# A change to a kernel

A Trainium2 kernel in raw Bass. Each change is traced through the code before it is run; then its result is given, and at the end why.

## The inputs

From the reference program:

~~~python
kernel_name = 'mk_seq_preln_d2_jaxref_r4_a28b4e'
~~~

The reference program's inputs, by name, type and shape:

~~~text
L0_attn_x: float32 [8, 512, 256]
L0_attn_Wqkv: float32 [768, 256]
L0_attn_bqkv: float32 [768]
L0_attn_Wproj: float32 [256, 256]
L0_attn_bproj: float32 [256]
L0_ffn_gate_w: float32 [256, 8]
L0_ffn_w1: float32 [8, 256, 1024]
L0_ffn_b1: float32 [8, 1024]
L0_ffn_w2: float32 [8, 1024, 256]
L0_ffn_b2: float32 [8, 256]
L1_attn_W_Q: float32 [16, 256, 1]
L1_attn_W_K: float32 [16, 256, 1]
L1_attn_W_V: float32 [16, 256, 64]
L1_attn_W_O: float32 [256, 64, 16]
L1_attn_ln1_w: float32 [256]
L1_attn_ln1_b: float32 [256]
L1_attn_ln2_w: float32 [256]
L1_attn_ln2_b: float32 [256]
L1_attn_W1: float32 [256, 1024]
L1_attn_b1: float32 [1024]
L1_attn_W2: float32 [1024, 256]
L1_attn_b2: float32 [256]
L1_ffn_router_w: float32 [256, 64]
L1_ffn_router_b: float32 [64]
L1_ffn_w1: float32 [64, 256, 64]
L1_ffn_b1: float32 [64, 64]
L1_ffn_w2: float32 [64, 64, 256]
L1_ffn_b2: float32 [64, 256]
L1_ffn_sw1: float32 [2, 256, 512]
L1_ffn_sb1: float32 [2, 512]
L1_ffn_sw2: float32 [2, 512, 256]
L1_ffn_sb2: float32 [2, 256]
~~~

## The kernel

This version passes the check below. Parts that the changes do not touch are left out, as marked.

~~~python
from contextlib import ExitStack
import numpy as np
import concourse.bass as bass
from concourse import mybir
F32 = mybir.dt.float32
F32R = mybir.dt.float32r
BF16 = mybir.dt.bfloat16
I32 = mybir.dt.int32
U32 = mybir.dt.uint32
ALU = mybir.AluOpType
ACT = mybir.ActivationFunctionType
AX = mybir.AxisListType
P = 128
B, S, D = 8, 512, 256
TOKENS = B * S
NT = TOKENS // P
TB = S // P
KC = D // P
# ... lines 19 to 21 left out
SLOT = 64
# ... lines 23 to 25 left out
        self.sem = ctx.enter_context(nc.semaphore(name))
        self.name, self.per_turn, self.base, self.n = name, per_turn, base, 0
    def tick(self, amount=1):
        self.n += amount
        return amount
    def at(self, count, turn=None):
        return (0 if turn is None else turn * self.per_turn) + (self.base + count)
    def close(self):
        assert self.per_turn in (0, self.n), (self.name, self.n)
def rsqrt_seed(dve, step, turn, guess, var):
    dve.tensor_scalar(guess.bitcast(I32), var.bitcast(I32), 1, None, ALU.logical_shift_right).then_inc(step.sem, step.tick())
    dve.wait_ge(step.sem, step.at(step.n, turn))
    dve.tensor_scalar(guess.bitcast(I32), guess.bitcast(I32), -1.0, float(0x5F3759DF), ALU.mult, ALU.add).then_inc(step.sem,
            step.tick())
    dve.wait_ge(step.sem, step.at(step.n, turn))
def rsqrt_refine(pool, step, turn, guess, half, tmp, three_halves):
    for _ in range(3):
# ... lines 43 to 50 left out
def attention0_phase(nc, g, t):
    W3 = 3 * D
    with ExitStack() as ctx:
        def sb(name, shape, dt=F32):
            return ctx.enter_context(nc.sbuf_tensor("a0_" + name, shape, dt))
        def ps(name, shape=(P, 512), dt=F32):
            return ctx.enter_context(nc.psum_tensor("a0_" + name, list(shape), dt))
        def sig(name, per_turn=0):
            return Signal(ctx, nc, "a0_" + name, per_turn)
        w_hi, w_lo = sb("w_hi", [P, KC, W3], F32R), sb("w_lo", [P, KC, W3], F32R)
# ... lines 61 to 70 left out
        stats, mv = sb("stats", [P, NT, 6]), sb("mv", [P, NT, 2])
        var, rstd, newton, half, ones = (sb(n_, [P, NT]) for n_ in ("var", "rstd", "newton", "half", "ones"))
# ... lines 73 to 75 left out
        turned = sb("turned", [P, 2, H0, DH0])
# ... lines 77 to 83 left out
        top = sb("top", [P, TB, 2])
# ... lines 85 to 101 left out
        for what, r, _ in ORDER:
# ... lines 103 to 108 left out
        stat_step, seeded, refined = sig("stat_step"), sig("seeded"), sig("refined")
# ... lines 110 to 157 left out
        def _(sp):
# ... lines 159 to 171 left out
        def _(pool):
# ... lines 173 to 184 left out
            def prepare():
                pool.wait_ge(w_split.sem, w_split.at(SPLITS))
                add_bias(0)
                stack(0, 0, range(TB // 2))
                pool.wait_ge(stat_step.sem, stat_step.at(PREPARED))
                pool.memset(newton[:, :], 0.0).then_inc(turn_step.sem, turn_step.tick(turn_step.per_turn - turn_step.n))
                pool.memset(half[:, :], 0.0).then_inc(stacked.sem, stacked.tick(stacked.per_turn - stacked.n))
                add_bias(1)
# ... lines 193 to 200 left out
        def _(dve):
# ... lines 202 to 239 left out
            def norm(s):
# ... lines 241 to 258 left out
            def prepare():
                norm(0)
                low_parts(0)
                for n in range(TB):
                    biased(0, 0, n)
                norm(1)
                free = att[:, :, :, :].rearrange("p (a q) h d -> p a q h d", a=2)
                for n in range(TB // 2, TB):
                    dve.wait_ge(qkv_taken.sem, qkv_taken.at(2 * n + 1, 0))
                    stack_tile(dve, n, 0, free[:, 0], free[:, 1], stat_step, stat_step, None)
                assert stat_step.n == PREPARED
# ... lines 270 to 315 left out
        def _(act):
# ... lines 317 to 346 left out
        def _(pe):
# ... lines 348 to 359 left out
            def project(s, n):
# ... lines 361 to 364 left out
                parts = [((xnT_hi[:, c, n * P:(n + 1) * P], xnT_lo[:, c, n * P:(n + 1) * P]), c) for c in range(KC)]
# ... lines 366 to 370 left out
            def prepare():
                pe.wait_ge(w_split.sem, w_split.at(SPLITS + 4))
                transpose_tokens(0)
                for n in range(TB):
                    project(0, n)
                pe.wait_ge(qkv_taken.sem, qkv_taken.at(2 * TB, 0))
            def body(s, m, more, after):
# ... lines 378 to 381 left out
                for what, r, step in ORDER:
                    if (what, r) in NUMBER:
# ... lines 384 to 390 left out
                        for n in range(TB):
                            j = int(what[1]) if what[0] == "k" else 0
                            src = k_stack[m][:, n, r, SLOT * j:SLOT * (j + 2)] if what[0] == "k" else \
# ... lines 394 to 444 left out
                for c in range(KC):
                    for n in range(TB):
                        src = att[:, n, :, :].rearrange("p h d -> p (h d)")[:, c * P:(c + 1) * P]
# ... lines 448 to 462 left out
ST = SLOT_TOKENS // P
# ... lines 464 to 466 left out
def route0_phase(nc, g, t):
    with ExitStack() as ctx:
        def sb(name, shape, dt=F32):
            return ctx.enter_context(nc.sbuf_tensor("r0_" + name, shape, dt))
        def sig(name, per_turn=0, base=0):
            return Signal(ctx, nc, "r0_" + name, per_turn, base)
# ... lines 473 to 476 left out
        stats, mv = sb("stats", [P, NT, 6]), sb("mv", [P, NT, 2])
        var, rstd, newton, half, three_halves = (sb(n_, [P, NT]) for n_ in ("var", "rstd", "newton", "half", "three_halves"))
# ... lines 479 to 482 left out
        logits = sb("logits", [P, NT, E0])
# ... lines 484 to 486 left out
        first = sb("first", [P, NT])
# ... lines 488 to 490 left out
        upto, base, one8 = sb("upto", [P, E0]), sb("base", [P, E0]), sb("one8", [P, E0])
        row_f, over = sb("row_f", [P, NT]), sb("over", [1, MAPPED])
# ... lines 493 to 496 left out
        loaded, split = sig("loaded"), sig("split")
# ... lines 498 to 500 left out
        logits_done, logits_taken = sig("logits_done", 2), sig("logits_taken", 2)
        route_step, picked, ranked, rows_ready = sig("route_step"), sig("picked"), sig("ranked"), sig("rows_ready")
        exp_step = sig("exp_step")
# ... lines 504 to 506 left out
        def _(sp):
# ... lines 508 to 515 left out
        def _(pool):
# ... lines 517 to 535 left out
        def _(dve):
# ... lines 537 to 610 left out
            src, k, hop = both[0], 1, 1
            while hop < NT:
# ... lines 613 to 617 left out
                src, k, hop = dst, k + 1, hop * 2
# ... lines 619 to 673 left out
        def _(act):
# ... lines 675 to 687 left out
        def _(pe):
# ... lines 689 to 713 left out
def experts0_phase(nc, g, t):
    with ExitStack() as ctx:
        def sb(name, shape, dt=F32):
            return ctx.enter_context(nc.sbuf_tensor("e0_" + name, shape, dt))
        def sig(name, per_turn=0, base=0):
            return Signal(ctx, nc, "e0_" + name, per_turn, base)
# ... lines 720 to 722 left out
        b1, b2 = [sb(f"b1_{k}", [P, FC0]) for k in range(2)], [sb(f"b2_{k}", [P, D]) for k in range(2)]
# ... lines 724 to 730 left out
        y_ps = [ctx.enter_context(nc.psum_tensor(f"e0_y_ps{n}", [P, 512], F32)) for n in range(ST)]
# ... lines 732 to 742 left out
        stored = [sig(f"stored{k}", 16, 16) for k in range(2)]
# ... lines 744 to 767 left out
        def _(sp):
# ... lines 769 to 782 left out
        def _(pool):
# ... lines 784 to 802 left out
        def _(dve):
# ... lines 804 to 846 left out
        def _(act):
# ... lines 848 to 871 left out
        def _(pe):
# ... lines 873 to 906 left out
HC = HD1 // P
# ... lines 908 to 910 left out
def attention1_phase(nc, g, t):
    with ExitStack() as ctx:
        def sb(name, shape, dt=F32):
            return ctx.enter_context(nc.sbuf_tensor("a1_" + name, shape, dt))
        def ps(name):
            return ctx.enter_context(nc.psum_tensor("a1_" + name, [P, S], F32))
        def sig(name, per_turn=0, base=0):
            return Signal(ctx, nc, "a1_" + name, per_turn, base)
        QUAD = 32
        ROWS = QUAD + H1
        parts = lambda name, shape: [sb(f"{name}_{part}", shape, F32R) for part in ("hi", "lo")]
        wqk, wv, wo = parts("wqk", [P, KC, 2, ROWS]), parts("wv", [P, KC, HD1]), parts("wo", [P, HC, D])
        w1, w2 = parts("w1", [P, KC, F1]), parts("w2", [P, FC1, D])
        select = sb("select", [P, 2, HC, P], F32R)
# ... lines 925 to 931 left out
        stats, mv = sb("stats", [P, NT, 6]), sb("mv", [P, NT, 2])
        var, inverse, newton, half, three_halves = (sb(n_, [P, 2, NT]) for n_ in ("var", "inverse", "newton", "half", "three_halves"))
        rstd, twice = inverse[:, 0, :], inverse[:, 1, :]
# ... lines 935 to 943 left out
        run, den = sb("run", [P, S]), sb("den", [ROWS, S])
# ... lines 945 to 956 left out
        loaded, piece_hi, split = sig("loaded"), sig("piece_hi"), sig("split")
        staged = [sig(f"staged{k}") for k in range(3)]
        stat_step, seeded, refined = sig("stat_step"), sig("seeded"), sig("refined")
# ... lines 960 to 964 left out
        weighted_ready, scanned, turned = sig("weighted_ready", 2 * HC), sig("scanned", 2 * HC), sig("turned", 2 * HC)
# ... lines 966 to 981 left out
        BIG = ((wqk, "wqk", KC, 2 * ROWS), (wv, "wv", KC, HD1), (select, "select1", 2 * HC, P), (wo, "wo", HC, D),
# ... lines 983 to 993 left out
        def _(sp):
# ... lines 995 to 1001 left out
            for m, (_, name, c, n) in enumerate(BIG):
                if m >= 3:
                    sp.wait_ge(split.sem, split.at(m - 2))
                src = t[name].rearrange("q c p f -> p (q c) f") if name == "select1" else t[name].rearrange("(c p) n -> p c n", p=P)
# ... lines 1006 to 1012 left out
        def _(pool):
# ... lines 1014 to 1023 left out
            def refine(s):
                pool.wait_ge(seeded2.sem, seeded2.at(3, s))
                refined2.n = 0
                rsqrt_refine(pool, refined2, s, rstd2[:, :], half2[:, :], newton2[:, :], three_halves[:, 0, 0:TB])
# ... lines 1028 to 1057 left out
        def _(dve):
# ... lines 1059 to 1071 left out
            def low_weights(pieces):
                for m in pieces:
                    _, _, c, n = BIG[m]
# ... lines 1075 to 1113 left out
            def front(s, m, at):
# ... lines 1115 to 1119 left out
                if at in ("low0", "low1"):
                    c = int(at[3])
                    dve.wait_ge(yF_hi.sem, yF_hi.at(c + 1, s))
                    dve.tensor_tensor(front_T[m][1][:, c, :], yT[:, c, :], front_T[m][0][:, c, :],
                                      ALU.subtract).then_inc(yF_lo.sem, yF_lo.tick())
                if at == "keys":
                    dve.wait_ge(trig_ready.sem, trig_ready.at(1, s))
                    dve.tensor_tensor_scan(run[0:ROWS, :], ones[0:ROWS, :].broadcast_to([ROWS, S]), trig[:, 1, :], 0.0,
                                           ALU.mult, ALU.add).then_inc(front_step.sem, front_step.tick())
                    dve.tensor_copy(k_rows[m][0:ROWS, :], trig[:, 1, :]).then_inc(rows_k.sem, rows_k.tick())
                    dve.wait_ge(front_step.sem, front_step.at(1, s))
                    dve.tensor_tensor(run[0:ROWS, :], trig[:, 0, :], run[0:ROWS, :], ALU.mult).then_inc(den_in.sem,
                            den_in.tick())
                    dve.wait_ge(rows_k.sem, rows_k.at(1, s))
                    dve.tensor_tensor(k_rows[m][2 * QUAD:2 * QUAD + ROWS, :], trig[:, 1, :], k_rows[m][0:ROWS, :],
                                      ALU.subtract).then_inc(rows_k.sem, rows_k.tick())
                if at == "queries":
# ... lines 1137 to 1142 left out
                    dve.tensor_tensor(den[:, :], trig[:, 0, :], den[:, :], ALU.mult).then_inc(front_step.sem, front_step.tick())
# ... lines 1144 to 1146 left out
                    dve.tensor_tensor(q_rows[m][2 * QUAD:2 * QUAD + ROWS, :], den[:, :], q_rows[m][0:ROWS, :],
                                      ALU.subtract).then_inc(rows_q.sem, rows_q.tick())
            def back(s, at):
                if at == "mix":
                    back_step.n = seeded2.n = 0
                    dve.wait_ge(wo_done.sem, wo_done.at(HC, s))
                    for n in range(TB):
                        dve.scalar_tensor_tensor(out=mixed[:, n, :], in0=g.x[:, s * TB + n, :], scalar=token(rstd, s, n),
                                                 in1=tile_of(wo_ps, n),
                                                 op0=ALU.mult, op1=ALU.add).then_inc(mixed_ready.sem, mixed_ready.tick())
# ... lines 1157 to 1166 left out
                    dve.tensor_scalar(half2[:, :], var2[:, :], 0.5, None, ALU.mult).then_inc(seeded2.sem, seeded2.tick())
                    rsqrt_seed(dve, seeded2, s, rstd2[:, :], var2[:, :])
                if at == "norm":
                    dve.wait_ge(refined2.sem, refined2.at(12, s))
                    for n in range(TB):
                        dve.tensor_scalar(zn[:, n, :], mixed[:, n, :], mv2[:, n, 0:1], rstd2[:, n:n + 1], ALU.subtract,
                                          ALU.mult).then_inc(znB.sem, znB.tick())
                if at == "low":
                    for c in range(KC):
                        dve.wait_ge(yB_hi.sem, yB_hi.at(c + 1, s))
                        dve.tensor_tensor(back_T[1][:, c, :], yT[:, c, :], back_T[0][:, c, :],
                                          ALU.subtract).then_inc(yB_lo.sem, yB_lo.tick())
# ... lines 1179 to 1186 left out
            def body(s, m, more_back, more_front):
                for c in range(HC):
# ... lines 1189 to 1193 left out
                    for j in range(2):
                        dve.tensor_tensor(weighted[:, ring, j, :], values[ring][:, :], kq_ps[j][:, :],
                                          ALU.mult).then_inc(weighted_ready.sem, weighted_ready.tick())
                    for j in range(2):
                        dve.wait_ge(weighted_ready.sem, weighted_ready.at(2 * c + j + 1, s))
                        dve.tensor_tensor_scan(running[j][:, :], ones[:, :].broadcast_to([P, S]), weighted[:, ring, j, :],
                                               0.0, ALU.mult, ALU.add).then_inc(scanned.sem, scanned.tick())
                    dve.wait_ge(q_done.sem, q_done.at(c + 1, s))
                    for j in range(2):
                        dve.wait_ge(scanned.sem, scanned.at(2 * c + j + 1, s))
                        dve.tensor_tensor(weighted[:, ring, j, :], running[j][:, :], kq_ps[j][:, :],
                                          ALU.mult).then_inc(turned.sem, turned.tick())
# ... lines 1206 to 1209 left out
                    if more_front and c in FRONT:
                        if more_back and FRONT[c] == "norm":
# ... lines 1212 to 1218 left out
            def first():
                for at in ("norm", "low0", "low1", "keys", "queries"):
                    front(0, 0, at)
            def tail():
                for at in ("norm", "low", "add"):
                    back(B - 1, at)
            turns(dve, first, body, tail)
        @block.scalar
        def _(act):
            for m, (w, _, c, n) in enumerate(BIG):
                act.wait_ge(staged[m % 3].sem, staged[m % 3].at(16 * (m // 3 + 1)))
                act.activation(select[:, :, :, :].rearrange("p q c f -> p (q c) f") if w is select else part_of(m, 0),
                               raw(m, c, n), ACT.Copy).then_inc(piece_hi.sem, piece_hi.tick())
            act.wait_ge(split.sem, split.at(len(BIG)))
            def channels(s, c, ps_, done, full, high, dst, scale, shift):
# ... lines 1234 to 1237 left out
                act.activation(dst[0][:, c, :], yT[:, c, :], ACT.Copy).then_inc(high.sem, high.tick())
            def front(s, m, at):
                if at in ("turn0", "turn1"):
# ... lines 1241 to 1250 left out
            def hidden_chunk(s, c):
# ... lines 1252 to 1259 left out
                act.activation(hidden_parts[:, c % 2, 0, :], hidden[c % 2][:, :], ACT.Copy).then_inc(hid_hi.sem, hid_hi.tick())
            def value_chunk(s, c):
# ... lines 1262 to 1264 left out
                act.activation(values[c % 2][:, :], v_ps[:, :], ACT.Copy).then_inc(v_taken.sem, v_taken.tick())
            FRONT = {1: "turn0", 2: "turn1", 4: "angles"}
            def body(s, m, more_back, more_front):
                value_chunk(s, 0)
                for c in range(HC):
# ... lines 1270 to 1282 left out
                    act.activation(head_parts[:, c % 2, 0, :], heads[c % 2][:, :], ACT.Copy).then_inc(heads_hi.sem,
# ... lines 1284 to 1286 left out
            def first():
                for at in ("turn0", "turn1", "angles"):
# ... lines 1289 to 1294 left out
            turns(act, first, body, tail)
        @block.tensor
        def _(pe):
            pe.wait_ge(split.sem, split.at(len(BIG)))
            TERMS = ((0, 0), (0, 1), (1, 0))
            def product(out, pairs):
                ops = [(l[a], r[b]) for l, r in pairs for a, b in TERMS]
                for m, (l, r) in enumerate(ops):
                    last = pe.matmul(out, l, r, start=(m == 0), stop=(m == len(ops) - 1))
                return last
            def tiles_product(banks, left, right, c, chunks, opening):
                for bank in banks if c == 0 else ():
                    pe.matmul(bank[:, :], opening[:, :], b2_rows[:, :, :].rearrange("p k d -> p (k d)"), start=True, stop=False)
                for n in range(TB):
                    for m, (a, b) in enumerate(TERMS):
# ... lines 1310 to 1312 left out
            def turn_tokens(ps_, c):
                for n in range(TB):
                    last = pe.transpose(ps_[:, n * P:(n + 1) * P], zn[:, n, c * P:(c + 1) * P], g.ident[:, :])
# ... lines 1316 to 1319 left out
            def front(s, m, at):
                if at == "turn0":
                    pe.wait_ge(znF.sem, znF.at(TB, s))
                    turn_tokens(v_ps, 0).then_inc(trF.sem, trF.tick())
                if at == "turn1":
# ... lines 1325 to 1358 left out
            def spread(rows, c):
                for j in range(2):
                    last = pe.matmul(kq_ps[j][:, :], select[:, j, c, :], rows[:, :], start=True, stop=True)
                return last
            FRONT = {1: "turn0", 2: "turn1", 4: "angles", 5: "denominator"}
            def body(s, m, more_back, more_front):
                pe.wait_ge(rows_q.sem, rows_q.at(2, s))
                value(s, m, 0)
                for c in range(HC):
                    if c:
                        pe.wait_ge(turned.sem, turned.at(2 * c, s))
                    spread(k_rows[m], c).then_inc(k_done.sem, k_done.tick())
# ... lines 1371 to 1378 left out
                    spread(q_rows[m], c).then_inc(q_done.sem, q_done.tick())
# ... lines 1380 to 1401 left out
            def first():
                for at in ("turn0", "turn1", "angles", "denominator"):
# ... lines 1404 to 1407 left out
                for c in range(FC1):
                    up(B - 1, c)
                    if c:
                        down(B - 1, c - 1)
                down(B - 1, FC1 - 1)
            turns(pe, first, body, tail)
E1, TOPK1, F1E = 64, 8, 64
ROUTED = E1 * F1E // P
SHARED = 2 * 512 // P
CH = ROUTED + SHARED
FAR = -3.0e38
def experts1_phase(nc, g, t, out):
    with ExitStack() as ctx:
        def sb(name, shape, dt=F32):
            return ctx.enter_context(nc.sbuf_tensor("e1_" + name, shape, dt))
        def ps(name):
            return ctx.enter_context(nc.psum_tensor("e1_" + name, [P, 512], F32))
        def sig(name, per_turn=0, base=0):
# ... lines 1426 to 1469 stand in the diff
        for m in range(CH * P // PIECE):
            for k in range(KC):
                PIECES.append((w1, k * CH * P + m * PIECE, t["w1_all"][k * P:(k + 1) * P, m * PIECE:(m + 1) * PIECE]))
            for q in range(2):
                at, rows = (2 * m + q) * PIECE, PIECE // D * P
                PIECES.append((w2, at, t["w2_all"][(2 * m + q) * rows:(2 * m + q + 1) * rows,
                                                   :].rearrange("(c p) d -> p c d", p=P)))
        def stage(k, src):
            return STAGES[k] if len(src.shape) == 2 else STAGES[k].rearrange("p (c d) -> p c d", d=D)
        def turns(engine, prepare, body):
            prepare(0, None)
            body(0, True, True)
            with engine.Fori(0, B - 2) as i:
                body(i + 1, True, False)
            body(B - 1, False, False)
        @block.sync
        def _(sp):
            def load_tokens(i):
                sp.dma_start(x_next[:, :, :], t["x3"][bass.ds(i, 1), :, :,
                                                      :].rearrange("o p n d -> p (o n) d")).then_inc(x_loaded.sem, x_loaded.tick(16))
# ... lines 1490 to 1515 stand in the diff
            turns(sp, lambda *_: None, body)
            sp.wait_ge(stored.sem, stored.at(B * 16))
# ... lines 1518 to 1547 stand in the diff
                dve.wait_ge(staged[m % 2].sem, staged[m % 2].at(16 * (m // 2 + 1)))
                dve.tensor_copy(piece[0], STAGES[m % 2]).then_inc(w_hi.sem, w_hi.tick())
                dve.wait_ge(w_hi.sem, w_hi.at(w_hi.n))
                dve.tensor_tensor(piece[1], STAGES[m % 2], piece[0], ALU.subtract).then_inc(w_ready.sem, w_ready.tick())
            def prepare(i, at):
# ... lines 1553 to 1559 stand in the diff
                if when("seed"):
                    dve.wait_ge(prep.sem, prep.at(prep.n, i))
                    dve.tensor_copy(half[:, 0:1], stats[:, 0, 0:1]).then_inc(prep.sem, prep.tick())
                    for n in range(TB):
                        dve.bn_aggr(mv[:, n, :], stats[:, n, :]).then_inc(prep.sem, prep.tick())
# ... lines 1565 to 1579 stand in the diff
                    dve.wait_ge(prep.sem, prep.at(prep.n, i))
                    dve.tensor_copy(g.scratch[:, 0:1], logits[:, 0, 0:1])
                    for n in range(TB):
                        dve.max(top8[:, n, :], logits[:, n, :]).then_inc(prep.sem, prep.tick())
                    dve.wait_ge(prep.sem, prep.at(prep.n, i))
                    dve.tensor_tensor(expd[:, :, :], logits[:, :, :], top8[:, :, 0:1].broadcast_to([P, TB, E1]),
                                      ALU.subtract).then_inc(exp_step.sem, 1)
                if when("keep"):
                    for n in range(TB):
                        dve.match_replace(kept[:, n, :], top8[:, n, :], logits[:, n, :], FAR).then_inc(prep.sem, prep.tick())
                    dve.wait_ge(exp_step.sem, exp_step.at(2, i))
                    dve.wait_ge(prep.sem, prep.at(prep.n, i))
                    dve.tensor_scalar(kept[:, :, :], kept[:, :, :], FAR, None, ALU.is_le).then_inc(prep.sem, prep.tick())
                    dve.wait_ge(prep.sem, prep.at(prep.n, i))
                    dve.tensor_tensor(kept[:, :, :], kept[:, :, :], expd[:, :, :], ALU.mult).then_inc(prep.sem, prep.tick())
                    dve.wait_ge(prep.sem, prep.at(prep.n, i))
                    dve.reduce_sum(total[:, :], kept[:, :, :], AX.X).then_inc(prep.sem, prep.tick())
                    dve.wait_ge(prep.sem, prep.at(prep.n, i))
                    dve.reciprocal(total[:, :], total[:, :]).then_inc(prep.sem, prep.tick())
# ... lines 1599 to 1620 stand in the diff
                                      ALU.subtract).then_inc(h_lo.sem, h_lo.tick())
                    if more and c in STEPS:
# ... lines 1623 to 1642 stand in the diff
                        prepare(i, at)
            turns(dve, first_preparation, body)
        @block.scalar
        def _(act):
            act.wait_ge(w_ready.sem, w_ready.at(AHEAD))
            def prepare(i, at):
                def when(name):
# ... lines 1650 to 1668 stand in the diff
                    if c >= 2:
                        act.wait_ge(h_lo.sem, h_lo.at(c - 1, i))
                    act.activation(h[:, c % 2, :], h_ps[c % 2][:, :], ACT.Silu, bias=b1[:, c:c + 1]).then_inc(h_ready.sem,
                            h_ready.tick())
                silu(0)
                for c in range(CH):
                    if c + 1 < CH:
                        silu(c + 1)
                    if c < ROUTED:
                        act.wait_ge(scaled.sem, scaled.at(c + 1, i))
                    else:
                        act.wait_ge(h_ready.sem, h_ready.at(c + 1, i))
                    if c >= 2:
                        act.wait_ge(down_done.sem, down_done.at(c - 1, i))
# ... lines 1683 to 1691 stand in the diff
            turns(act, prepare, body)
        @block.tensor
        def _(pe):
            pe.wait_ge(w_ready.sem, w_ready.at(AHEAD))
            TERMS = ((0, 0), (0, 1), (1, 0))
            def prepare(i, at):
                def when(name):
                    return at is None or at == name
                for k in range(KC):
                    if when(f"turn{k}"):
                        pe.wait_ge(normed.sem, normed.at(TB, i))
                        if k:
# ... lines 1704 to 1722 stand in the diff
                def up(c):
                    if first and c % 8 == 0:
                        pe.wait_ge(w_ready.sem, w_ready.at(AHEAD + GROUP * (c // 8) + 2))
                    if c >= 2:
                        pe.wait_ge(h_ready.sem, h_ready.at(c - 1, i))
                    ops = [(w1[a][:, k, c * P:(c + 1) * P], yT[b][:, k, :]) for k in range(KC) for a, b in TERMS]
# ... lines 1729 to 1750 stand in the diff
                            last = pe.matmul(y_ps[n][:, 0:D], h_parts[c % 2][a][:, n * P:(n + 1) * P], w2[b][:, c, :],
                                             start=False, stop=(c == CH - 1 and m == 2))
                        if c == CH - 1:
                            last.then_inc(y_done.sem, y_done.tick())
                    if c < CH - 1:
# ... lines 1756 to 1767 stand in the diff
            turns(pe, prepare, body)
class Globals:
    pass
def build(nc, t, out):
    with ExitStack() as ctx:
        g = Globals()
        g.ident = ctx.enter_context(nc.sbuf_tensor("ident_f32", [P, P], F32))
        g.three_halves = ctx.enter_context(nc.sbuf_tensor("three_halves", [P, TB], F32))
        g.scratch = ctx.enter_context(nc.sbuf_tensor("scratch", [P, 16], F32))
        t["x3"] = nc.dram_tensor("x3", [B, P, TB, D], F32, kind="Internal").ap()
        t["sorted_x"] = nc.dram_tensor("sorted_x", [MAPPED * SLOT_TOKENS, D], F32, kind="Internal").ap()
        t["sorted_y"] = nc.dram_tensor("sorted_y", [MAPPED * SLOT_TOKENS, D], F32, kind="Internal").ap()
        with ExitStack() as room:
            g.x = room.enter_context(nc.sbuf_tensor("x", [P, NT, D], F32))
            attention0_phase(nc, g, t)
            g.row = [room.enter_context(nc.sbuf_tensor(f"row{k}", [P, NT], I32)) for k in range(2)]
            g.share = [room.enter_context(nc.sbuf_tensor(f"share{k}", [P, NT], F32)) for k in range(2)]
            g.slot_expert = room.enter_context(nc.sbuf_tensor("slot_expert", [1, MAPPED], I32))
            with ExitStack() as normed:
                g.y = normed.enter_context(nc.sbuf_tensor("y0", [P, NT, D], F32))
                g.zeros = normed.enter_context(nc.sbuf_tensor("zeros", [P, 8 * D], F32))
# ... lines 1789 to 1792 left out
def layouts(a):
# ... lines 1794 to 1808 left out
    out["ident"] = np.eye(P, dtype=np.float32)
# ... lines 1810 to 1818 left out
    for q, name in enumerate(("L1_attn_W_Q", "L1_attn_W_K")):
# ... lines 1820 to 1829 left out
    select = np.zeros((2, HC, P, P), np.float32)
    for c in range(HC):
        for f in range(P):
            for j in range(2):
                for part in range(2):
                    select[j, c, (2 * part + j) * 32 + 2 * c + f // DH1, f] = 1.0
    out["select1"] = select
    out["router1"], out["router_b1"], out["b2_all"], out["sb2"] = a["L1_ffn_router_w"], a["L1_ffn_router_b"], a["L1_ffn_b2"], a["L1_ffn_sb2"]
# ... lines 1838 to 1841 left out
    out["owner"] = np.tile(np.eye(E1, dtype=np.float32), (2, 1))
    return {k: np.ascontiguousarray(v_) for k, v_ in out.items()}
def kernel(**inputs):
# ... lines 1845 to 1850 left out
    for name, value in layouts({k: _np.asarray(v_) for k, v_ in inputs.items()}).items():
        arrays["in_" + name] = value
        t[name] = nc.dram_tensor("in_" + name, list(value.shape), _mybir.dt.from_np(value.dtype), kind="ExternalInput").ap()
    out = nc.dram_tensor("out_0", [B, S, D], F32, kind="ExternalOutput").ap()
    build(nc, t, out)
    return _run(nc, [arrays], core_ids=[0]).results[0]["out_0"]
~~~

## The check

Each version is built for the chip and then run in the instruction-level simulator with its race detector on. The run must end, and the outputs must be finite and agree with the reference within bounds. A version can fail by a data race, a semaphore race, a deadlock, NaN or inf, wrong values, a read of memory that it has not written, or a refusal by the build. The simulator fills memory that was never written with NaN and refuses most reads of bytes that still belong to an earlier tile. The race detector takes semaphore waits and drains, with what follows from them, as order. Queue order serves between TensorE's matmuls and transposes, except in the row-tile case below; on another engine it does not order a compute instruction's write after an earlier compute instruction's read, whatever the distance. It also counts as data races, when nothing orders them, two engines on one PSUM bank and 32-partition quadrant, reads included; two matmuls from different row tiles of one tiling mode into one bank and quadrant; and two Pool instructions in which different Q7 cores both read or both write the same 16 partitions, the cores being counted from each operand's start partition. A wait on an engine's compute instruction covers its earlier compute instructions. Most reads of SBUF or PSUM bytes last written under another tensor's name are refused, padding included.

## Change 1, to the kernel above

~~~diff
--- before.py
+++ after.py
@@ -1426,44 +1426,50 @@
             return Signal(ctx, nc, "e1_" + name, per_turn, base)
         parts = lambda name, shape: [sb(f"{name}_{part}", shape, F32R) for part in ("hi", "lo")]
         w1, w2 = parts("w1", [P, KC, CH * P]), parts("w2", [P, CH, D])
-        b2 = parts("b2", [P, D])
+        BIASES = E1 + 2
+        b2 = sb("b2", [P, D])
         b1 = sb("b1", [P, CH])
         router, router_b = sb("router", [P, KC, E1]), sb("router_b", [P, E1])
-        shared_b = sb("shared_b", [P, D])
-        owner = sb("owner", [P, E1])
-        select = [sb(f"select{k}", [P, P], F32R) for k in range(2)]
-        stats, mv = sb("stats", [P, TB, 6]), sb("mv", [P, TB, 2])
+        SPREADS = 3
+        spread = [sb(f"spread{k}", [P, S]) for k in range(SPREADS)]
+        top8 = sb("top8", [P, TB, TOPK1])
+        stats, mv = top8[:, :, 0:6], sb("mv", [P, TB, 2])
         var, rstd, newton, half = (sb(n_, [P, TB]) for n_ in ("var", "rstd", "newton", "half"))
         x_next = sb("x_next", [P, TB, D])
         stage_buf = sb("stage_buf", [P, 1024])
         x_res = sb("x_res", [P, TB, D])
         yT_next = sb("yT_next", [P, KC, S])
         yT = parts("yT", [P, KC, S])
-        logits, expd, kept = (sb(n_, [P, TB, E1]) for n_ in ("logits", "expd", "kept"))
-        top8 = sb("top8", [P, TB, TOPK1])
+        picks = sb("picks", [P, 2, TB, E1])
+        logits, expd = picks[:, 0], picks[:, 1]
+        kept_one = sb("kept_one", [P, TB, BIASES])
+        kept = kept_one[:, :, 0:E1]
+        share_rows = picks[0:BIASES, :].rearrange("p a n e -> p (a n e)")
+        share_store = nc.dram_tensor("share_store", [E1, S], F32, kind="Internal").ap()
         total = sb("total", [P, TB])
-        share = sb("share", [P, S], F32R)
         h = sb("h", [P, 2, S])
         h_parts = [parts(f"h{k}", [P, S]) for k in range(2)]
         h_ps = [ps("h0_ps"), ps("h1_ps")]
-        share_ps = ps("share_ps")
         pro_ps = ps("pro_ps")
         y_ps = [ps(f"y{n}_ps") for n in range(TB)]
         small, staged, w_hi, w_ready = sig("small"), [sig(f"staged{k}") for k in range(2)], sig("w_hi"), sig("w_ready")
         x_loaded = sig("x_loaded", 16)
-        prep, seeded, refined = sig("prep", 23), sig("seeded", 3), sig("refined", 12)
-        normed, turned, yT_ready = sig("normed", TB), sig("turned", KC), sig("yT_ready", KC)
-        logits_done, exp_step = sig("logits_done", 1), sig("exp_step", 2)
-        share_ready, shareT_done, share_hi, share_lo = sig("share_ready", 1), sig("shareT_done", 1), sig("share_hi",
-                1), sig("share_lo", 1)
+        prep, refined = sig("prep", 26), sig("refined", 12)
+        normed, prepared, yT_ready = sig("normed", TB), sig("prepared", KC + 2), sig("yT_ready", KC)
+        LOGITS, SHARES = KC + 1, KC + 2
+        SEEDED = 2 * TB + 5
+        exp_step = sig("exp_step", 2)
+        share_ready, shares_out = sig("share_ready", 1), sig("shares_out", 1)
+        share_stored = sig("share_stored", 16)
+        spread_landed = [sig(f"spread_landed{k}", 32 * len(range(k, ROUTED, SPREADS))) for k in range(SPREADS)]
         y_hi, y_lo = sig("y_hi", KC), sig("y_lo", KC)
         up_done, h_ready = sig("up_done", CH), sig("h_ready", CH)
-        select_made, share_spread, scaled = sig("select_made", ROUTED), sig("share_spread", ROUTED, 2), sig("scaled", ROUTED)
+        scaled = sig("scaled", ROUTED)
         h_hi, h_lo, down_done = sig("h_hi", CH), sig("h_lo", CH), sig("down_done", CH - 1)
         y_done, added = sig("y_done", TB), sig("added", TB, 1)
-        res_loaded, res_ready, stored = sig("res_loaded", 16), sig("res_ready", 1), sig("stored", 16, 16)
+        res_loaded, stored = sig("res_loaded", 16), sig("stored", 16, 16)
         block = ctx.enter_context(nc.Block())
-        PIECE, GROUP, AHEAD = 1024, 4, 3
+        PIECE, GROUP, AHEAD = 1024, 4, 1
         STAGES = [stage_buf[:, :], x_res[:, :, :].rearrange("p a b -> p (a b)")]
         flat = lambda tile: tile[:, :, :].rearrange("p a b -> p (a b)")
         PIECES = []
@@ -1490,26 +1496,55 @@
             load_tokens(0)
             for dst, src in (
                 (b1[:, :], t["b1_all"][:, :]), (router[:, :, :], t["router1"].rearrange("(c p) e -> p c e", p=P)),
-                (router_b[:, :], t["router_b1"].partition_broadcast(P)), (owner[:, :], t["owner"][:, :]),
-                (h[0:E1, 0, 0:D], t["b2_all"][:, :]), (h[E1:P, 0, 0:D], t["b2_all"][:, :]),
-                (shared_b[:, :], t["sb2"][0].partition_broadcast(P)), (h[:, 1, 0:D], t["sb2"][1].partition_broadcast(P)),
+                (router_b[:, :], t["router_b1"].partition_broadcast(P)),
+                (b2[0:E1, :], t["b2_all"][:, :]), (b2[E1:BIASES, :], t["sb2"][:, :]),
             ):
                 sp.dma_start(dst, src).then_inc(small.sem, small.tick(16))
-            for m, (_, _, src) in enumerate(PIECES):
-                if m == GROUP + len(STAGES):
-                    sp.wait_ge(turned.sem, turned.at(KC, 0))
-                    load_tokens(1)
+            def load_piece(m):
+                src = PIECES[m][2]
                 if m >= len(STAGES):
                     sp.wait_ge(w_ready.sem, w_ready.at(AHEAD + m - len(STAGES) + 1))
                 sp.dma_start(stage(m % 2, src), src).then_inc(staged[m % 2].sem, staged[m % 2].tick(16))
-            sp.wait_ge(w_ready.sem, w_ready.at(AHEAD + len(PIECES)))
+            def store_shares(i):
+                sp.wait_ge(shares_out.sem, shares_out.at(1, i))
+                sp.dma_start(share_store[:, :], share_rows[0:E1, :]).then_inc(share_stored.sem, share_stored.tick(16))
+                sp.wait_ge(share_stored.sem, share_stored.at(16, i))
+            def spread_shares(c, i):
+                k = c % SPREADS
+                for e in range(2):
+                    row = share_store[2 * c + e:2 * c + e + 1, :]
+                    sp.dma_start(spread[k][e * F1E:(e + 1) * F1E, :],
+                                 row.broadcast_to([F1E, S])).then_inc(spread_landed[k].sem, 16)
+            for m in range(GROUP + len(STAGES)):
+                load_piece(m)
+            sp.wait_ge(prepared.sem, prepared.at(KC, 0))
+            load_tokens(1)
+            store_shares(0)
+            for c in range(SPREADS):
+                spread_shares(c, 0)
             def body(i, more, first):
-                sp.wait_ge(stored.sem, stored.at(0, i))
-                sp.dma_start(x_res[:, :, :], t["x3"][bass.ds(i, 1), :, :,
-                                                     :].rearrange("o p n d -> p (o n) d")).then_inc(res_loaded.sem, res_loaded.tick(16))
                 if more and not first:
-                    sp.wait_ge(turned.sem, turned.at(KC, i))
+                    sp.wait_ge(prepared.sem, prepared.at(KC, i))
                     load_tokens(i + 1)
+                if not first:
+                    sp.wait_ge(stored.sem, stored.at(0, i))
+                    sp.dma_start(x_res[:, :, :], t["x3"][bass.ds(i, 1), :, :,
+                                                         :].rearrange("o p n d -> p (o n) d")).then_inc(res_loaded.sem, res_loaded.tick(16))
+                for c in range(ROUTED):
+                    if c + SPREADS < ROUTED:
+                        sp.wait_ge(scaled.sem, scaled.at(c + 1, i))
+                        spread_shares(c + SPREADS, i)
+                    if first and c % 2 and GROUP + len(STAGES) + c // 2 < len(PIECES):
+                        load_piece(GROUP + len(STAGES) + c // 2)
+                if first:
+                    sp.wait_ge(w_ready.sem, w_ready.at(AHEAD + len(PIECES)))
+                    sp.dma_start(x_res[:, :, :], t["x3"][bass.ds(i, 1), :, :,
+                                                         :].rearrange("o p n d -> p (o n) d")).then_inc(res_loaded.sem, res_loaded.tick(16))
+                if more:
+                    sp.wait_ge(scaled.sem, scaled.at(ROUTED, i))
+                    store_shares(i + 1)
+                    for c in range(SPREADS):
+                        spread_shares(c, i + 1)
                 sp.wait_ge(added.sem, added.at(TB, i))
                 sp.dma_start(out[bass.ds(i, 1), :, :].rearrange("o (n p) d -> p (o n) d", p=P),
                              x_res[:, :, :]).then_inc(stored.sem, stored.tick(16))
@@ -1518,30 +1553,19 @@
         @block.gpsimd
         def _(pool):
             def refine(i):
-                pool.wait_ge(seeded.sem, seeded.at(3, i))
+                pool.wait_ge(prep.sem, prep.at(SEEDED, i))
                 refined.n = 0
                 rsqrt_refine(pool, refined, i, rstd[:, :], half[:, :], newton[:, :], g.three_halves[:, :])
-            pool.wait_ge(small.sem, small.at(8 * 16))
             def body(i, more, first):
-                for c in range(ROUTED):
-                    pool.wait_ge(share_spread.sem, share_spread.at(c - 1, i))
-                    columns = owner[:, 2 * c:2 * c + 2].unsqueeze(2).broadcast_to([P, 2, F1E])
-                    pool.tensor_tensor(select[c % 2][:, :].rearrange("p (a f) -> p a f", a=2), columns, columns,
-                                       ALU.mult).then_inc(select_made.sem, select_made.tick())
-                    if more and c == 7:
-                        refine(i + 1)
+                if more:
+                    refine(i + 1)
             turns(pool, lambda i, _: refine(i), body)
         @block.vector
         def _(dve):
-            dve.wait_ge(small.sem, small.at(8 * 16))
-            dve.tensor_copy(b2[0][:, :], h[:, 0, 0:D]).then_inc(w_hi.sem, w_hi.tick())
-            dve.wait_ge(w_hi.sem, w_hi.at(w_hi.n))
-            dve.memset(var[:, :], 1.0).then_inc(share_spread.sem, share_spread.base)
+            dve.wait_ge(small.sem, small.at(5 * 16))
             dve.memset(half[:, :], 1.0).then_inc(added.sem, added.base)
             dve.memset(total[:, :], 1.0).then_inc(stored.sem, stored.base)
-            dve.tensor_tensor(b2[1][:, :], h[:, 0, 0:D], b2[0][:, :], ALU.subtract).then_inc(w_ready.sem, w_ready.tick())
-            dve.tensor_tensor(shared_b[:, :], shared_b[:, :], h[:, 1, 0:D], ALU.add).then_inc(w_ready.sem, w_ready.tick())
-            dve.memset(top8[:, :, :], 0.0).then_inc(w_ready.sem, w_ready.tick())
+            dve.memset(kept_one[:, :, E1:BIASES], 1.0).then_inc(w_ready.sem, w_ready.tick())
             def split_piece(m):
                 w, at, _ = PIECES[m]
                 piece = [flat(part)[:, at:at + PIECE] for part in w]
@@ -1553,7 +1577,7 @@
                 def when(name):
                     return at is None or at == name
                 if when("stats"):
-                    prep.n = seeded.n = 0
+                    prep.n = 0
                     dve.wait_ge(x_loaded.sem, x_loaded.at(16, i))
                     for n in range(TB):
                         dve.bn_stats(stats[:, n, :], x_next[:, n, :]).then_inc(prep.sem, prep.tick())
@@ -1565,15 +1589,16 @@
                     dve.wait_ge(prep.sem, prep.at(prep.n, i))
                     dve.tensor_scalar(var[:, :], mv[:, :, 1], EPS, None, ALU.add).then_inc(prep.sem, prep.tick())
                     dve.wait_ge(prep.sem, prep.at(prep.n, i))
-                    dve.tensor_scalar(half[:, :], var[:, :], 0.5, None, ALU.mult).then_inc(seeded.sem, seeded.tick())
-                    rsqrt_seed(dve, seeded, i, rstd[:, :], var[:, :])
+                    dve.tensor_scalar(half[:, :], var[:, :], 0.5, None, ALU.mult).then_inc(prep.sem, prep.tick())
+                    rsqrt_seed(dve, prep, i, rstd[:, :], var[:, :])
+                    assert prep.n == SEEDED
                 if when("norm"):
                     dve.wait_ge(refined.sem, refined.at(12, i))
                     for n in range(TB):
                         dve.tensor_scalar(x_next[:, n, :], x_next[:, n, :], mv[:, n, 0:1], rstd[:, n:n + 1], ALU.subtract,
                                           ALU.mult).then_inc(normed.sem, normed.tick())
                 if when("top"):
-                    dve.wait_ge(logits_done.sem, logits_done.at(1, i))
+                    dve.wait_ge(prepared.sem, prepared.at(LOGITS, i))
                     dve.tensor_tensor(logits[:, :, :], pro_ps[:, 0:TB * E1].rearrange("p (n e) -> p n e", n=TB),
                                            router_b[:, :].unsqueeze(1).broadcast_to([P, TB,
                                                    E1]), ALU.add).then_inc(prep.sem, prep.tick())
@@ -1599,22 +1624,19 @@
                     dve.wait_ge(prep.sem, prep.at(prep.n, i))
                     dve.tensor_tensor(kept[:, :, :], kept[:, :, :], total[:, :].unsqueeze(2).broadcast_to([P, TB, E1]),
                                       ALU.mult).then_inc(share_ready.sem, share_ready.tick())
-                if when("share"):
-                    dve.wait_ge(share_hi.sem, share_hi.at(1, i))
-                    dve.tensor_tensor(share[E1:P, :], pro_ps[0:E1, :], share[0:E1, :], ALU.subtract).then_inc(share_lo.sem,
-                            share_lo.tick())
                 if when("split"):
                     for k in range(KC):
                         dve.wait_ge(y_hi.sem, y_hi.at(k + 1, i))
                         dve.tensor_tensor(yT[1][:, k, :], yT_next[:, k, :], yT[0][:, k, :], ALU.subtract).then_inc(y_lo.sem,
                                 y_lo.tick())
-            STEPS = {5: "stats", 6: "seed", 10: "norm", 18: "top", 22: "keep", ROUTED + 2: "share"}
+            STEPS = {5: "stats", 6: "seed", 10: "norm", 18: "top", 22: "keep"}
             def body(i, more, first):
                 for c in range(CH):
                     if c < ROUTED:
                         dve.wait_ge(h_ready.sem, h_ready.at(c + 1, i))
-                        dve.wait_ge(share_spread.sem, share_spread.at(c + 1, i))
-                        dve.tensor_tensor(h[:, c % 2, :], h[:, c % 2, :], share_ps[:, :], ALU.mult).then_inc(scaled.sem,
+                        landed = spread_landed[c % SPREADS]
+                        dve.wait_ge(landed.sem, landed.at(32 * (c // SPREADS + 1), i))
+                        dve.tensor_tensor(h[:, c % 2, :], h[:, c % 2, :], spread[c % SPREADS][:, :], ALU.mult).then_inc(scaled.sem,
                                 scaled.tick())
                     dve.wait_ge(h_hi.sem, h_hi.at(c + 1, i))
                     dve.tensor_tensor(h_parts[c % 2][1][:, :], h[:, c % 2, :], h_parts[c % 2][0][:, :],
@@ -1623,20 +1645,15 @@
                         prepare(i + 1, STEPS[c])
                     if first and c % 2 and GROUP + c // 2 < len(PIECES):
                         split_piece(GROUP + c // 2)
-                    if c == (34 if first else 12):
-                        dve.wait_ge(res_loaded.sem, res_loaded.at(16, i))
-                        dve.tensor_tensor(x_res[:, :, :], x_res[:, :, :],
-                                          shared_b[:, :].unsqueeze(1).broadcast_to([P, TB,
-                                                  D]), ALU.add).then_inc(res_ready.sem, res_ready.tick())
                 if more:
                     prepare(i + 1, "split")
-                dve.wait_ge(res_ready.sem, res_ready.at(1, i))
+                dve.wait_ge(res_loaded.sem, res_loaded.at(16, i))
                 for n in range(TB):
                     dve.wait_ge(y_done.sem, y_done.at(n + 1, i))
                     dve.tensor_tensor(x_res[:, n, :], x_res[:, n, :], y_ps[n][:, 0:D], ALU.add).then_inc(added.sem,
                             added.tick())
             def first_preparation(i, _):
-                for at in ("stats", "seed", 0, 1, "norm", 2, 3, "top", "keep", "share", "split"):
+                for at in ("stats", "seed", 0, 1, "norm", 2, 3, "top", "keep", "split"):
                     if at in range(GROUP):
                         split_piece(at)
                     else:
@@ -1650,19 +1667,19 @@
                     return at is None or at == name
                 for k in range(KC):
                     if when(f"turn{k}"):
-                        act.wait_ge(turned.sem, turned.at(k + 1, i))
+                        act.wait_ge(prepared.sem, prepared.at(k + 1, i))
                         act.activation(yT_next[:, k, :], pro_ps[:, :], ACT.Copy).then_inc(yT_ready.sem, yT_ready.tick())
                 if when("exp"):
                     act.wait_ge(exp_step.sem, exp_step.at(1, i))
                     act.activation(expd[:, :, :], expd[:, :, :], ACT.Exp).then_inc(exp_step.sem, 1)
                 if when("share"):
-                    act.wait_ge(shareT_done.sem, shareT_done.at(1, i))
-                    act.activation(share[0:E1, :], pro_ps[0:E1, :], ACT.Copy).then_inc(share_hi.sem, share_hi.tick())
+                    act.wait_ge(prepared.sem, prepared.at(SHARES, i))
+                    act.activation(share_rows, pro_ps[0:BIASES, :], ACT.Copy).then_inc(shares_out.sem, shares_out.tick())
                 if when("split"):
                     act.wait_ge(yT_ready.sem, yT_ready.at(KC, i))
                     for k in range(KC):
                         act.activation(yT[0][:, k, :], yT_next[:, k, :], ACT.Copy).then_inc(y_hi.sem, y_hi.tick())
-            STEPS = {12: "turn0", 14: "turn1", 20: "exp"}
+            STEPS = {12: "turn0", 14: "turn1", 20: "exp", 28: "share"}
             def body(i, more, first):
                 def silu(c):
                     act.wait_ge(up_done.sem, up_done.at(c + 1, i))
@@ -1683,9 +1700,6 @@
                     act.activation(h_parts[c % 2][0][:, :], h[:, c % 2, :], ACT.Copy).then_inc(h_hi.sem, h_hi.tick())
                     if more and c in STEPS:
                         prepare(i + 1, STEPS[c])
-                    if more and c == ROUTED + 1:
-                        act.wait_ge(share_spread.sem, share_spread.at(ROUTED, i))
-                        prepare(i + 1, "share")
                 if more:
                     act.wait_ge(up_done.sem, up_done.at(CH, i))
                     prepare(i + 1, "split")
@@ -1704,19 +1718,20 @@
                             pe.wait_ge(yT_ready.sem, yT_ready.at(k, i))
                         for n in range(TB):
                             last = pe.transpose(pro_ps[:, n * P:(n + 1) * P], x_next[:, n, k * P:(k + 1) * P], g.ident[:, :])
-                        last.then_inc(turned.sem, turned.tick())
+                        last.then_inc(prepared.sem, prepared.tick())
                 if when("logits"):
                     pe.wait_ge(yT_ready.sem, yT_ready.at(KC, i))
                     for n in range(TB):
                         for k in range(KC):
                             last = pe.matmul(pro_ps[:, n * E1:(n + 1) * E1], yT_next[:, k, n * P:(n + 1) * P],
                                              router[:, k, :], start=(k == 0), stop=(k == KC - 1))
-                    last.then_inc(logits_done.sem, logits_done.tick())
+                    last.then_inc(prepared.sem, prepared.tick())
                 if when("share"):
                     pe.wait_ge(share_ready.sem, share_ready.at(1, i))
                     for n in range(TB):
-                        last = pe.matmul(pro_ps[0:E1, n * P:(n + 1) * P], kept[:, n, :], g.ident[:, :], start=True, stop=True)
-                    last.then_inc(shareT_done.sem, shareT_done.tick())
+                        last = pe.matmul(pro_ps[0:BIASES, n * P:(n + 1) * P], kept_one[:, n, :], g.ident[:, :],
+                                         start=True, stop=True)
+                    last.then_inc(prepared.sem, prepared.tick())
             STEPS = {11: "turn0", 13: "turn1", 16: "logits", 26: "share"}
             def body(i, more, first):
                 pe.wait_ge(y_lo.sem, y_lo.at(KC, i))
@@ -1729,22 +1744,14 @@
                     for m, (l, r) in enumerate(ops):
                         last = pe.matmul(h_ps[c % 2][:, :], l, r, start=(m == 0), stop=(m == len(ops) - 1))
                     last.then_inc(up_done.sem, up_done.tick())
-                def spread(c):
-                    pe.wait_ge(select_made.sem, select_made.at(c + 1, i))
-                    if c:
-                        pe.wait_ge(scaled.sem, scaled.at(c, i))
-                    else:
-                        pe.wait_ge(share_lo.sem, share_lo.at(1, i))
-                    pe.matmul(share_ps[:, :], select[c % 2][:, :], share[:, :], start=True,
-                              stop=True).then_inc(share_spread.sem, share_spread.tick())
                 def down(c):
                     if first and c % 8 == 0:
                         pe.wait_ge(w_ready.sem, w_ready.at(AHEAD + GROUP * (c // 8 + 1)))
                     if c == 0:
                         pe.wait_ge(added.sem, added.at(0, i))
+                        pe.wait_ge(shares_out.sem, shares_out.at(1, i))
                         for n in range(TB):
-                            for m in range(2):
-                                pe.matmul(y_ps[n][:, 0:D], share[:, n * P:(n + 1) * P], b2[m][:, :], start=(m == 0), stop=False)
+                            pe.matmul(y_ps[n][:, 0:D], share_rows[:, n * P:(n + 1) * P], b2[0:BIASES, :], start=True, stop=False)
                     pe.wait_ge(h_lo.sem, h_lo.at(c + 1, i))
                     for n in range(TB):
                         for m, (a, b) in enumerate(TERMS):
@@ -1756,12 +1763,9 @@
                         last.then_inc(down_done.sem, down_done.tick())
                 up(0)
                 up(1)
-                spread(0)
                 for c in range(CH):
                     if c + 2 < CH:
                         up(c + 2)
-                    if c + 1 < ROUTED:
-                        spread(c + 1)
                     down(c)
                     if more and c in STEPS:
                         prepare(i + 1, STEPS[c])
~~~

### Trace

**Step 1. Hunks in order.**
- Declarations: `b2` becomes one fp32 tile; `shared_b`, `owner`, `select`, `share`, `share_ps` go. New: `spread0..2` [128,512], `picks` [128,2,4,64] holding `logits`/`expd`/`share_rows`, `kept_one` [128,4,66], `stats` inside `top8`, DRAM `share_store`. Semaphores: `prep` 26, `prepared` 4, `shares_out`, `share_stored`, `spread_landed*`; `AHEAD` 1.
- SP: 5 small loads, `load_piece`, `store_shares`, `spread_shares`, reordered `x_res` load.
- Pool: only `refine`.
- DVE: setup, `prep` counts, multiply by `spread`, late `res_loaded` wait.
- ACT: `share` copies 66 rows at c=28.
- PE: `prepared`, 66-row transpose, one fp32 bias matmul per y bank, `spread` removed.

**Step 2. Space.** CH = 32+8 = 40. w1 and w2, hi and lo: 163840 B. b2 1024, b1 160, router 512, router_b 256, spread 6144, top8 128, mv 32, four [P,4] 64: 172160. x_next, stage_buf, x_res, yT_next 16384: 188544. yT 8192, picks 2048, kept_one 1056, total 16, h 4096, h_parts 8192: 212144. ident, three_halves, scratch 592: 212736. The usable size is about 208 KiB, some 212,800 B. It fits by under 100 B, and with next to nothing left if small tiles are padded to 32 B. Coarser padding or builder constants could use this up; the allocator's rounding is not printed. PSUM uses 2+1+4 = 7 banks.

**Step 3. Counts of `prep`.** bn_stats 4, copy 1, bn_aggr 4, var 1, half 1, seed 2: 13 = `SEEDED`. The old total of 23 plus the 3 moved from `seeded` is 26. Pool waits for 26i+13; later `prep` increments follow DVE's `refined` wait in "norm". All increments come from DVE.

**Step 4. Counts of `prepared`.** PE increments at turn0, turn1, logits, share: 1, 2, 3, 4. `LOGITS`=3 and `SHARES`=4 match that order.

**Step 5. Setup.** Five DMAs give `small` 80. DVE waits for 80, then the memset of `kept_one[:, :, E1:BIASES]` raises `w_ready` to 1. ACT (b1) and PE (router, b2) wait `w_ready.at(AHEAD)`, so they inherit the DMAs. Pool reads none of those loads. The ones columns are written before PE reads them. `var` and `top8` lose only initial fills; max writes all eight columns before match_replace.

**Step 6. Is `stats` in `top8` safe?** bn_stats writes columns 0:6, bn_aggr reads them, and "top" waits on `prep` values beyond bn_aggr before max. The next bn_stats (c=5) comes after "keep", where `prep.wait` follows match_replace. Those waits order the overwrite, not queue order.

**Step 7. `picks` reused as `share_rows`.** ACT writes 66×512 after `prepared` 4, which follows `share_ready`, hence all DVE reads of logits and expd. PE reads it in down(0) after `shares_out`; SP stores rows 0..63 after `shares_out` and waits `share_stored`. The next DVE write is "top" at c=18. By then DVE has waited `h_ready`, which follows up(c) issued after down(0), and `spread_landed`, which follows the store. Both readers are closed.

**Step 8. Does `pro_ps` lose protection?** The old path had `share_lo`. The new turn0 transpose at c=11 comes after PE's `shares_out.at(1, i)` in down(0), so ACT's read is over. Logits read by DVE precedes `share_ready`, which PE waits on before the 66-row write. No two engines meet in the bank.

**Step 9. Spread ring.** Slot uses over 32 chunks are 11, 11, 10, giving 352, 352, 320 per turn. c=0 waits 32 on slot 0; c=3 waits 64; c=31 (slot 1) waits 352. Two DMAs share a semaphore, and the Trainium skill's DMA page warns that a partial count can be filled by a later transfer. Here the wait is for both full counts, and the next pair on the slot is issued after `scaled.at(c + 1, i)`, which follows that wait. Next-turn chunks 0..2 follow `scaled` 32. Data and semaphore are both ordered.

**Step 10. `share_store` in DRAM.** Its reads are issued after `share_stored`. Its next write comes after `scaled.at(ROUTED, i)`, before which DVE waited for all the landed counts. The read has step 0 only on the source, which is allowed.

**Step 11. SP against DVE in turn 0, deadlock?** The prologue loads 0..5; load 5 waits `w_ready` 5 (piece 3), split before "top". `store_shares(0)` waits on ACT preparation, which does not need SP further. There are 20 pieces. c=1: chunk 4 is issued, then load 6 waits 6, piece 4, split by DVE at c=1. c=3: load 7 waits piece 5, at c=3. c=27: load 19 waits piece 17, at c=27, with chunk 30 already issued. DVE splits 19 at c=31; PE needs it at down(32). up(32) in PE iteration 30 needs piece 17. No cycle.

**Step 12. c=28.** ACT waits for PE's share of iteration 26, which needs h_lo(27) and `share_ready` from c=22, itself fed by exp at c=20. All precede ACT's block. SP then stores shares i+1 before waiting on `added`, which does not feed it. No cycle.

**Step 13. `x_res`.** In turn 0 it is loaded after `w_ready` 21, so the last staging read (piece 19) is over. Later turns wait `stored.at(0, i)` = 16i+16: DVE's 16 and i stores. DVE waits `res_loaded` before adding. `load_tokens(i+1)` follows the transposes of turn i.

**Step 14. Pool and removed waits.** Pool runs refine(i+1) after value 13 only. `half` and `rstd` are rewritten by DVE after the previous `refined` wait. The `h`, `h_parts` and `h_ps` waits (`scaled`, `h_lo`, `down_done`, `h_ready`) remain. `yT` still goes through `up_done` and `y_lo`.

**Step 15. Values and legality.** `share_rows` flattens 2·4·64 = 512 with column n·128+p, the order of `h`. Chunk c puts expert 2c on partitions 0..63 and 2c+1 on 64..127, as the select did. Rows 64, 65 are ones and meet both sb2 rows, replacing the shared_b sum. Bias operands are both fp32, [66,128] and [66,256], into half a bank. `start=True` opens each y bank once and later matmuls accumulate. K=66 and M=66 start at partition 0. The two SBUF inputs of the DVE multiply start in one quadrant.

**Step 16. Weighing.** The riskiest new access is `share_rows` over `logits`/`expd`; it closes by the `h_ready` wait, whose up(c) follows down(0), and the landed waits. The residual risk is the thin space margin and unseen builder details. The forecast is a pass.

Verdict before the run: it passes the check (chance of passing: 85 in 100).

### Result

The version passed the check.

## Why change 1 passed

A near version failed with a data race:

~~~text
RaceCondition: Single-core race (core 0)
WRITE(share_store) without proper synchronization with prior op READ(share_store) that updates e1_spread_landed2 to 624, but this WRITE only waited on e1_spread_landed2 >= 608. Both are SDMA packets (numbered per (queue, engine) ring, over the whole run, in the order their producers registered them): prior is packets on HWDGE queue of SP (qSPDynamicHW) engines 0,1,2,3,4,5,6,7,8,9,10,11,12,13,14,15 (#395 on engine 0); current is packets on HWDGE queue of SP (qSPDynamicHW) engines 0,1,2,3,4,5,6,7,8,9,10,11,12,13,14,15 (#401 on engine 0): the two DMAs spray these bytes over their engines differen [cut]
[cut]
~~~

From that version to this one:

~~~diff
--- before.py
+++ after.py
@@ -1542,7 +1542,7 @@
                                                          :].rearrange("o p n d -> p (o n) d")).then_inc(res_loaded.sem, res_loaded.tick(16))
                 if more:
+                    sp.wait_ge(scaled.sem, scaled.at(ROUTED, i))
                     store_shares(i + 1)
                     for c in range(SPREADS):
-                        sp.wait_ge(scaled.sem, scaled.at(ROUTED - (ROUTED - 1 - c) % SPREADS, i))
                         spread_shares(c, i + 1)
                 sp.wait_ge(added.sem, added.at(TB, i))
~~~

The fragile place is `share_store`, one DRAM buffer rewritten every turn while SP's spread DMAs still read it. This version issues `sp.wait_ge(scaled.sem, scaled.at(ROUTED, i))` before `store_shares(i + 1)`. DVE raises `scaled` for chunk c only after `landed.at(32 * (c // SPREADS + 1), i)`, so value 32 implies that all 64 spread DMAs of the turn have landed.

The near version had only per-slot waits after the store. Before the store, SP's last relevant wait was `scaled.at(c + 1, i)` at c=28, covering chunks up to 28. On slot 2 that reaches chunk 26: nine pairs, 288, and with turn 0's 320 it gives the message's 608. Chunk 29's first DMA takes the count to 624, so its read was unordered with the write. Those numbers place the race in turn 1. Turn 0 was likely covered by SP's wait for all pieces, since `split_piece(19)` follows the landed wait of chunk 31.

The rule comes from the message and the Trainium skill's DMA page: one queue does not order two DMAs that spray the shared bytes over their engines differently, and a wait on the completion count does.

On a chip. No chip run of this version is shown, and a pass in the simulator leaves that open.

The trace in hindsight. The forecast was right. Step 10 decided it: it put the next `share_store` write after `scaled.at(ROUTED, i)` and tied that to the landed counts; step 9 supplied the counts 352, 352, 320. Recounted: 212736 B of space, 26 for `prep`, 4 for `prepared`, 20 pieces, 608 and 624 consistent with step 9. The pass settles step 2's doubt about allocator rounding at the thin margin. Step 16 ranked the `picks` reuse as riskiest; the near run shows the DRAM buffer of step 10 was at least as exposed. Step 2 rested partly on unprinted allocator rules.

To carry over. When a DRAM staging buffer is rewritten each turn, check that the wait before the write covers the completion of every DMA that reads it and sprays the shared bytes over its engines differently from the write, including the last on each ring slot. Waits that protect the destination slots but come after the write do not help.
